# Rescheduling the attention broadcast, its consumers and the exponential, with a matching PSUM bank reassignment, in a hand-synchronised five-engine graph-attention and layernorm pipeline

A Trainium2 kernel in raw Bass, reviewed for correctness before it was run.

## The reference

~~~python
import numpy as np
import jax
import jax.numpy as jnp
def _softmax(x, axis=-1):
    return jax.nn.softmax(x, axis=axis)
def _gelu(x):
    return jax.nn.gelu(x, approximate=True)
def _silu(x):
    return jax.nn.silu(x)
def _sigmoid(x):
    return jax.nn.sigmoid(x)
def _layernorm(x, axis=-1, eps=1e-05):
    m = jnp.mean(x, axis=axis, keepdims=True)
    v = jnp.var(x, axis=axis, keepdims=True)
    return (x - m) / jnp.sqrt(v + eps)
def _scatter_add(tgt, idx, src, axis=0):
    return tgt.at[idx].add(src)
def _segment_sum(src, seg, n):
    return jax.ops.segment_sum(src, seg, n)
kernel_name = 'mk_adj_resnorm_d2_adj_r2_c2de1d'
def setup_inputs(seed: int=0):
    np.random.seed(seed)
    _w = jnp.asarray
    def _rec_inputs():
        import jax
        import jax.numpy as jnp
        _gk = jax.random.key(seed)
        x = 7.22e-05 + 1 * jax.random.normal(jax.random.fold_in(_gk, 1), (128, 64, 512), jnp.float32)
        _a = jax.random.bernoulli(jax.random.fold_in(_gk, 2), 0.0625, (64, 64))
        _a = jnp.logical_or(_a, jnp.swapaxes(_a, -1, -2))
        _a = jnp.logical_or(_a, jnp.eye(64, dtype=bool))
        _af = _a.astype(jnp.float32)
        adj = _af
        return (x, adj)
    x, adj = _rec_inputs()
    def _L0_gnn_setup():
        import jax, jax.numpy as jnp
        import numpy as np
        EPS = 1e-08
        def _row_stochastic_causal(A, causal_mask):
            A = A * causal_mask
            deg = jnp.maximum(A.sum(axis=-1, keepdims=True), EPS)
            return A / deg
        key = jax.random.key(seed)
        k = jax.random.split(key, 5)
        B, N, D = (4, 1024, 512)
        s = 1.0 / np.sqrt(D)
        h = jax.random.normal(k[0], (B, N, D), dtype=jnp.float32)
        W_lang = jax.random.normal(k[1], (D, D), dtype=jnp.float32) * s
        W_grav = jax.random.normal(k[2], (D, D), dtype=jnp.float32) * s
        W_V = jax.random.normal(k[3], (D, D), dtype=jnp.float32) * s
        W_O = jax.random.normal(k[4], (D, D), dtype=jnp.float32) * s
        causal_mask = jnp.tril(jnp.ones((N, N), dtype=jnp.float32))
        gate_logit = jnp.zeros((), jnp.float32)
        log_sigma = jnp.zeros((), jnp.float32)
        return {'h': h, 'causal_mask': causal_mask, 'W_lang': W_lang, 'W_grav': W_grav, 'W_V': W_V, 'W_O': W_O, 'gate_logit': gate_logit, 'log_sigma': log_sigma}
    _L0_gnn_all = _L0_gnn_setup()
    _L0_gnn_in = {k: v for k, v in _L0_gnn_all.items() if k in ('W_lang', 'W_grav', 'W_V', 'W_O', 'gate_logit', 'log_sigma')}
    del _L0_gnn_all
    def _L1_gnn_setup():
        import jax, jax.numpy as jnp
        import numpy as np
        DIM = 199
        K_HOP = 3
        def _khop_support(n, k):
            A = np.eye(n, dtype=np.float64)
            idx = np.arange(n)
            A[idx, (idx + 1) % n] = 1.0
            A[(idx + 1) % n, idx] = 1.0
            S = np.linalg.matrix_power(A, k)
            return (S > 0).astype(np.float32)
        key = jax.random.key(seed)
        kx, kk = jax.random.split(key)
        batch, n, f = (128, DIM, 512)
        x = jax.random.normal(kx, (batch, n, f), dtype=jnp.float32)
        support = jnp.asarray(_khop_support(n, K_HOP))
        limit = float(np.sqrt(6.0 / (n + n)))
        kernel = jax.random.uniform(kk, (n, n), minval=-limit, maxval=limit, dtype=jnp.float32)
        bias = jnp.zeros((f,), dtype=jnp.float32)
        return {'x': x, 'support': support, 'kernel': kernel, 'bias': bias}
    _L1_gnn_all = _L1_gnn_setup()
    _L1_gnn_in = {k: v for k, v in _L1_gnn_all.items() if k in ('bias',)}
    del _L1_gnn_all
    return {'x': x, 'adj': adj, 'L0_gnn_W_lang': _L0_gnn_in['W_lang'], 'L0_gnn_W_grav': _L0_gnn_in['W_grav'], 'L0_gnn_W_V': _L0_gnn_in['W_V'], 'L0_gnn_W_O': _L0_gnn_in['W_O'], 'L0_gnn_gate_logit': _L0_gnn_in['gate_logit'], 'L0_gnn_log_sigma': _L0_gnn_in['log_sigma'], 'L1_gnn_bias': _L1_gnn_in['bias']}
def reference(x, adj, L0_gnn_W_lang, L0_gnn_W_grav, L0_gnn_W_V, L0_gnn_W_O, L0_gnn_gate_logit, L0_gnn_log_sigma, L1_gnn_bias):
    import jax
    import jax.numpy as jnp
    def _L0_gnn_ref(h, causal_mask, W_lang, W_grav, W_V, W_O, gate_logit, log_sigma):
        import jax, jax.numpy as jnp
        import numpy as np
        EPS = 1e-08
        def _row_stochastic_causal(A, causal_mask):
            A = A * causal_mask
            deg = jnp.maximum(A.sum(axis=-1, keepdims=True), EPS)
            return A / deg
        z_l = jnp.einsum('bnd,ed->bne', h, W_lang)
        z_g = jnp.einsum('bnd,ed->bne', h, W_grav)
        v = jnp.einsum('bnd,ed->bne', h, W_V)
        N = h.shape[-2]
        not_eye = 1.0 - jnp.eye(N, dtype=h.dtype)
        zn = z_l / jnp.maximum(jnp.linalg.norm(z_l, axis=-1, keepdims=True), EPS)
        A_l = jnp.maximum(jnp.einsum('bnd,bmd->bnm', zn, zn), 0.0) * not_eye
        sq = jnp.sum(z_g * z_g, axis=-1, keepdims=True)
        d2 = jnp.maximum(sq + jnp.swapaxes(sq, -1, -2) - 2.0 * jnp.einsum('bnd,bmd->bnm', z_g, z_g), 0.0)
        sigma = jnp.exp(log_sigma)
        A_g = jnp.exp(-d2 / (2.0 * sigma * sigma)) * not_eye
        K_l = _row_stochastic_causal(A_l, causal_mask)
        K_g = _row_stochastic_causal(A_g, causal_mask)
        w_l = jax.nn.sigmoid(gate_logit)
        K = w_l * K_l + (1.0 - w_l) * K_g
        out = jnp.einsum('bnm,bmd->bnd', K, v)
        return jnp.einsum('bnd,ed->bne', out, W_O)
    def _L1_gnn_ref(x, support, kernel, bias):
        import jax, jax.numpy as jnp
        import numpy as np
        DIM = 199
        K_HOP = 3
        def _khop_support(n, k):
            A = np.eye(n, dtype=np.float64)
            idx = np.arange(n)
            A[idx, (idx + 1) % n] = 1.0
            A[(idx + 1) % n, idx] = 1.0
            S = np.linalg.matrix_power(A, k)
            return (S > 0).astype(np.float32)
        W = support * kernel
        out = jnp.einsum('bnf,nm->bmf', x, W)
        out = out + bias
        return out
    x = _layernorm(x + _L0_gnn_ref(x, adj, L0_gnn_W_lang, L0_gnn_W_grav, L0_gnn_W_V, L0_gnn_W_O, L0_gnn_gate_logit, L0_gnn_log_sigma), axis=-1)
    x = _layernorm(x + _L1_gnn_ref(x, adj, adj, L1_gnn_bias), axis=-1)
    return x
_drawn_inputs = setup_inputs
def setup_inputs(seed=0):
    import zlib
    import numpy as np
    out = dict(_drawn_inputs(seed))
    spreads = {'L1_gnn_bias': (0.0, 0.1)}
    factors = {}
    for name, (base, spread) in spreads.items():
        noise = np.random.default_rng([zlib.crc32(name.encode()), seed]).standard_normal(out[name].shape)
        drawn = base * np.exp(spread * noise) if base else spread * noise
        out[name] = jnp.asarray(drawn.astype(out[name].dtype))
    for name, factor in factors.items():
        out[name] = (out[name] * factor).astype(out[name].dtype)
    return out
~~~

## The kernel before

This version deadlocked:

~~~text
DeadlockException: Deadlock detected!
simulate(): machine quiescent with 15 timeline(s) still parked — deadlock:
  core 0 I-1891: parked on SemWait { wait: SyncWait { sync_type: semaphore, id: 127, ant_name: Some("proj_filled"), wait_mode: sem_ge_reg, wait_value: None, wait_reg: Some("Activation_tmp_1888") }, receive_overhead_ns: 8 }
  core 0 I-2386: parked on SemWait { wait: SyncWait { sync_type: semaphore, id: 128, ant_name: Some("proj_hi"), wait_mode: sem_ge_reg, wait_value: None, wait_reg: Some("DVE_tmp_2383") }, receive_overhead_ns: 7 }
  core 0 I-3095: parked on SemWait { wait: SyncWait { sync_type: semaphore, id: 143, ant_name: Some("stat1"), wait_mode: sem_ge_reg, wait_value: None, wait_reg: Some("Pool_tmp_3092") }, receive_overhead_ns: 35 }
  core 0 I-3096: parked on DeviceAcquire { device: Engine { engine: Pool, component: WAIT_STAGE }, role: OTHER, parts: DeviceParts { mask: 65535, mode: 0 } }
  core 0 I-3306: parked on SemWait { wait: SyncWait { sync_type: semaphore, id: 126, ant_name: Some("hT_lo_ready"), wait_mode: sem_ge_reg, wait_value: None, wait_reg: Some("SP_tmp_92") }, receive_overhead_ns: 0 }
  core 0 I-3321: parked on DeviceAcquire { device: Engine { engine: Activation, component: WAIT_STAGE }, role: OTHER, parts: DeviceParts { mask: 65535, mode: 0 } }
  core 0 I-3327: parked on DeviceAcquire { device: Engine { engine: DVE, component: WAIT_STAGE }, role: OTHER, parts: DeviceParts { mask: 65535, mode: 0 } }
[cut]
~~~

~~~python
from contextlib import ExitStack
import concourse.bass as bass
from concourse import mybir
GRAPHS, NODES, DIM = 128, 64, 512
PART = 128
TOKENS = GRAPHS * NODES
BLOCK = 512
NB = TOKENS // BLOCK
TPB = BLOCK // PART
DC = DIM // PART
TRI = DC * (DC + 1) // 2
FILLS = 2 * DC + TPB
RING = 4
EPS = 1e-8
LN_EPS = 1e-5
(SUM_A, SUM_B, DIAG, SQ, SQ_MAX, GRAV_ROWS, DIAG_R, COS_ROWS, DIST, COS, A_LANG, A_GRAV, DEG,
 DEG_MAX, DEG_INV, FACTOR, SCALED, K_A, K_B) = range(1, 20)
ATTN_STEPS = 19
def tri(i, j):
    return (i * DC - i * (i - 1) // 2 + (j - i)) * PART
def build(nc, x, xT, adj, w_lang, w_grav, w_v, w_oT, gate, log_sigma, bias, consts, out):
    fp32, fp32r = mybir.dt.float32, mybir.dt.float32r
    ALU, ACT, AX = mybir.AluOpType, mybir.ActivationFunctionType, mybir.AxisListType
    x_blk = x.rearrange("(s t p) d -> s p t d", t=TPB, p=PART)
    out_blk = out.rearrange("(s t p) d -> s p t d", t=TPB, p=PART)
    with ExitStack() as ctx:
        def sb(name, shape, dt=fp32):
            return ctx.enter_context(nc.sbuf_tensor(name, shape, dt))
        def sem(name):
            return ctx.enter_context(nc.semaphore(name))
        h = sb("h", [PART, TPB, DIM])
        hT = sb("hT", [PART, DC, BLOCK])
        hT_hi = [sb(f"hT_hi{p}", [PART, DC, BLOCK], fp32r) for p in range(2)]
        hT_lo = [sb(f"hT_lo{p}", [PART, DC, BLOCK], fp32r) for p in range(2)]
        UT_hi = sb("UT_hi", [PART, DC, 2, BLOCK], fp32r)
        UT_lo = sb("UT_lo", [PART, DC, 2, BLOCK], fp32r)
        y_hi = sb("y_hi", [PART, TPB, DIM], fp32r)
        y_lo = sb("y_lo", [PART, TPB, DIM], fp32r)
        U_hi = [sb(f"U_hi{w}", [PART, TRI * PART], fp32r) for w in range(2)]
        U_lo = [sb(f"U_lo{w}", [PART, TRI * PART], fp32r) for w in range(2)]
        MT_hi = sb("MT_hi", [PART, DC, DIM], fp32r)
        MT_lo = sb("MT_lo", [PART, DC, DIM], fp32r)
        PT = sb("PT", [PART, TPB, 2, PART])
        S = sb("S", [PART, 2, TPB, NODES])
        D = sb("D", [PART, 2, TPB, NODES])
        K = sb("K", [PART, TPB, PART])
        KT_hi = sb("KT_hi", [PART, TPB, PART], fp32r)
        KT_lo = sb("KT_lo", [PART, TPB, PART], fp32r)
        r = sb("r", [PART, TPB, DIM])
        h1_hi = sb("h1_hi", [PART, TPB, DIM], fp32r)
        h1_lo = sb("h1_lo", [PART, TPB, DIM], fp32r)
        o = sb("o", [PART, TPB, DIM])
        w_stage = sb("w_stage", [PART, DC, DIM])
        W1 = sb("W1", [PART, PART])
        W1_hi = sb("W1_hi", [PART, PART], fp32r)
        W1_lo = sb("W1_lo", [PART, PART], fp32r)
        cst = sb("cst", [PART, 2 * PART + NODES])
        ident = cst[:, 0:PART]
        same = cst[:, PART:2 * PART]
        eye = cst[:, 2 * PART:2 * PART + NODES]
        adj2 = sb("adj2", [PART, NODES])
        mask = sb("mask", [PART, NODES])
        bias_b = sb("bias_b", [PART, DIM])
        scal = sb("scal", [PART, 2])
        gain = sb("gain", [PART, 2, TPB])
        wtmp = sb("wtmp", [PART, 4])
        neg_c = sb("neg_c", [PART, 1])
        sq = sb("sq", [PART, 2, TPB])
        rq = sb("rq", [PART, TPB])
        rn = sb("rn", [PART, TPB])
        deg = sb("deg", [PART, 2, TPB])
        minus_half = sb("minus_half", [PART, TPB])
        minus_one = sb("minus_one", [PART, TPB])
        ln_eps = sb("ln_eps", [PART, TPB])
        st = [sb(f"st{n}", [PART, TPB, 6]) for n in range(2)]
        mv = [sb(f"mv{n}", [PART, TPB, 2]) for n in range(2)]
        var_e = [sb(f"var_e{n}", [PART, TPB]) for n in range(2)]
        rstd = [sb(f"rstd{n}", [PART, TPB]) for n in range(2)]
        neg_m = [sb(f"neg_m{n}", [PART, TPB]) for n in range(2)]
        shift = [sb(f"shift{n}", [PART, TPB]) for n in range(2)]
        ring = [ctx.enter_context(nc.psum_tensor(f"ring{b}", [PART, BLOCK], fp32))
                for b in range(RING)]
        lowp = ctx.enter_context(nc.psum_tensor("lowp", [PART, TPB, 2, PART], fp32))
        highp = ctx.enter_context(nc.psum_tensor("highp", [PART, TPB, 2, PART], fp32))
        low2 = lowp[:, :, :, :].rearrange("p (b t) w n -> p b (t w n)", b=2)
        high2 = highp[:, :, :, :].rearrange("p (b t) w n -> p b (t w n)", b=2)
        bcast = low2[:, 0, :].rearrange("p (w t n) -> p w t n", w=2, t=TPB)
        mix_bank = [low2[:, 1, :], high2[:, 0, :], high2[:, 1, :], low2[:, 1, :]]
        KTp = high2[:, 1, :].rearrange("p (t n) -> p t n", t=TPB)
        w_loaded = [sem(f"w_loaded{n}") for n in range(4 * DC)]
        small_loaded = sem("small_loaded")
        hT_loaded = sem("hT_loaded")
        h_loaded = sem("h_loaded")
        out_stored = sem("out_stored")
        w_hi_ready = sem("w_hi_ready")
        w_lo_ready = sem("w_lo_ready")
        act_setup = sem("act_setup")
        dve_setup = sem("dve_setup")
        pool_setup = sem("pool_setup")
        hT_hi_ready = sem("hT_hi_ready")
        hT_lo_ready = sem("hT_lo_ready")
        proj_filled = sem("proj_filled")
        proj_hi = sem("proj_hi")
        proj_lo = sem("proj_lo")
        gram_filled = sem("gram_filled")
        gram_taken = sem("gram_taken")
        pt_filled = sem("pt_filled")
        attn_step = sem("attn_step")
        rnorm_ready = sem("rnorm_ready")
        bcast_filled = sem("bcast_filled")
        exp_ready = sem("exp_ready")
        kt_filled = sem("kt_filled")
        kt_hi_ready = sem("kt_hi_ready")
        kt_lo_ready = sem("kt_lo_ready")
        ky_filled = sem("ky_filled")
        ky_taken = sem("ky_taken")
        stat = [sem(f"stat{n}") for n in range(2)]
        ln_step = [sem(f"ln_step{n}") for n in range(2)]
        h1_ready = sem("h1_ready")
        h1_lo_ready = sem("h1_lo_ready")
        mix_filled = sem("mix_filled")
        mix_taken = sem("mix_taken")
        out_ready = sem("out_ready")
        SMALL_LOADS = 6
        w_raw = [r, o, h, w_stage]
        w_hi = [UT_hi[:, :, 0, :], UT_hi[:, :, 1, :], y_hi[:, :, :], h1_hi[:, :, :]]
        w_lo = [UT_lo[:, :, 0, :], UT_lo[:, :, 1, :], y_lo[:, :, :], h1_lo[:, :, :]]
        def ge(eng, semaphore, value):
            if not isinstance(value, int) or value > 0:
                eng.wait_ge(semaphore, value)
        def live(s, back):
            return not isinstance(s, int) or 0 <= s - back < NB
        def pipeline(eng, iteration):
            iteration(0, 0)
            iteration(1, 1)
            with eng.Fori(1, NB // 2 - 1) as i:
                iteration(2 * i, 0)
                iteration(2 * i + 1, 1)
            for s in range(NB - 2, NB + 2):
                iteration(s, s % 2)
        block = ctx.enter_context(nc.Block())
        @block.sync
        def _(sp):
            def load_weight(n, w):
                for c in range(DC):
                    sp.dma_start(w_raw[n][:, c, :], w[c * PART:(c + 1) * PART, :])\
                        .then_inc(w_loaded[n * DC + c], 16)
            load_weight(0, w_lang)
            load_weight(1, w_grav)
            load_weight(2, w_v)
            load_weight(3, w_oT)
            sp.dma_start(hT[:, :, :], xT[0]).then_inc(hT_loaded, 16)
            sp.dma_start(cst[:, :], consts).then_inc(small_loaded, 16)
            for g in range(2):
                sp.dma_start(adj2[g * NODES:(g + 1) * NODES, :], adj).then_inc(small_loaded, 16)
            sp.dma_start(bias_b[:, :], bias.to_broadcast([PART, DIM])).then_inc(small_loaded, 16)
            sp.dma_start(scal[:, 0:1], gate.to_broadcast([PART, 1])).then_inc(small_loaded, 16)
            sp.dma_start(scal[:, 1:2], log_sigma.to_broadcast([PART, 1])).then_inc(small_loaded, 16)
            sp.wait_ge(hT_lo_ready, 1)
            sp.dma_start(hT[:, :, :], xT[1]).then_inc(hT_loaded, 16)
            def iteration(s, p):
                if live(s, -2):
                    sp.wait_ge(hT_lo_ready, s + 2)
                    sp.dma_start(hT[:, :, :], xT[s + 2]).then_inc(hT_loaded, 16)
                if live(s, 2):
                    sp.wait_ge(out_ready, TPB * (s - 1))
                    sp.dma_start(out_blk[s - 2], o[:, :, :]).then_inc(out_stored, 16)
                if live(s, 0):
                    if isinstance(s, int) and s == 0:
                        sp.wait_ge(w_lo_ready, 3 * DC)
                    else:
                        sp.wait_ge(ky_taken, TPB * s)
                    sp.dma_start(h[:, :, :], x_blk[s]).then_inc(h_loaded, 16)
            pipeline(sp, iteration)
            sp.wait_ge(out_stored, 16 * NB)
        @block.tensor
        def _(pe):
            def three_pass(dst, terms, done, start=True, stop=True):
                last = None
                for n, (a_hi, a_lo, b_hi, b_lo) in enumerate(terms):
                    pe.matmul(dst, a_hi, b_hi, start=(start and n == 0), stop=False)
                    pe.matmul(dst, a_hi, b_lo, start=False, stop=False)
                    last = pe.matmul(dst, a_lo, b_hi, start=False, stop=(stop and n == len(terms) - 1))
                if done is not None:
                    last.then_inc(done, 1)
            fill = 0
            for k in range(DC):
                pe.wait_ge(w_lo_ready, k + 1)
                for i in range(DC):
                    sl = slice(i * PART, (i + 1) * PART)
                    three_pass(ring[i][:, 0:DIM - i * PART],
                               [(UT_hi[:, k, 0, sl], UT_lo[:, k, 0, sl],
                                 UT_hi[:, k, 0, i * PART:], UT_lo[:, k, 0, i * PART:])],
                               proj_filled if k == DC - 1 else None, start=(k == 0), stop=(k == DC - 1))
            fill = DC
            for w in range(1, 2):
                for i in range(DC):
                    ge(pe, proj_lo, fill - RING + 1)
                    terms = []
                    for k in range(DC):
                        sl = slice(i * PART, (i + 1) * PART)
                        terms.append((UT_hi[:, k, w, sl], UT_lo[:, k, w, sl],
                                      UT_hi[:, k, w, i * PART:], UT_lo[:, k, w, i * PART:]))
                    if i == 0:
                        pe.wait_ge(w_lo_ready, DC * (w + 1))
                    three_pass(ring[fill % RING][:, 0:DIM - i * PART], terms, proj_filled)
                    fill += 1
            pe.wait_ge(w_lo_ready, 4 * DC)
            for i in range(DC):
                ge(pe, proj_lo, fill - RING + 1)
                sl = slice(i * PART, (i + 1) * PART)
                three_pass(ring[fill % RING][:, :],
                           [(y_hi[:, k, sl], y_lo[:, k, sl], h1_hi[:, k, :], h1_lo[:, k, :])
                            for k in range(DC)], proj_filled)
                fill += 1
            def project(s, p, w, j):
                n = w * DC + j
                ge(pe, proj_lo, FILLS * (s + 1) + n - RING + 1)
                three_pass(ring[n % RING][:, :],
                           [(U_hi[w][:, tri(i, j):tri(i, j) + PART], U_lo[w][:, tri(i, j):tri(i, j) + PART],
                             hT_hi[p][:, i, :], hT_lo[p][:, i, :]) for i in range(j + 1)], proj_filled)
            def value_tile(s, p, t):
                n = 2 * DC + t
                ge(pe, proj_lo, FILLS * (s + 1) + n - RING + 1)
                sl = slice(t * PART, (t + 1) * PART)
                three_pass(ring[n % RING][:, :],
                           [(hT_hi[p][:, c, sl], hT_lo[p][:, c, sl], MT_hi[:, c, :], MT_lo[:, c, :])
                            for c in range(DC)], proj_filled)
            def gram_tile(s, p, t):
                sl = slice(t * PART, (t + 1) * PART)
                three_pass(lowp[:, t, :, :],
                           [(hT_hi[p][:, j, sl], hT_lo[p][:, j, sl], UT_hi[:, j, :, sl], UT_lo[:, j, :, sl])
                            for j in range(DC)], gram_filled if t == TPB - 1 else None)
            def attend_tile(k, t):
                if t == 0:
                    pe.wait_ge(kt_lo_ready, k + 1)
                if t >= 2:
                    pe.wait_ge(ky_taken, TPB * k + t - 1)
                three_pass(high2[:, t % 2, :],
                           [(KT_hi[:, t, :], KT_lo[:, t, :], y_hi[:, t, :], y_lo[:, t, :])], ky_filled)
            def iteration(s, p):
                cur, prev = live(s, 0), live(s, 1)
                if cur:
                    pe.wait_ge(hT_lo_ready, s + 1)
                    for j in range(DC):
                        project(s, p, 0, j)
                    for j in range(DC - 1):
                        project(s, p, 1, j)
                if prev:
                    pe.wait_ge(attn_step, ATTN_STEPS * (s - 1) + K_B)
                    ge(pe, mix_taken, TPB * (s - 1))
                    for t in range(TPB):
                        last = pe.transpose(KTp[:, t, :], K[:, t, :], ident)
                    last.then_inc(kt_filled, 1)
                if cur:
                    project(s, p, 1, DC - 1)
                    pe.wait_ge(proj_lo, FILLS * (s + 1) + 2 * DC)
                    gram_tile(s, p, 0)
                    gram_tile(s, p, 1)
                if prev:
                    attend_tile(s - 1, 0)
                if cur:
                    gram_tile(s, p, 2)
                if prev:
                    attend_tile(s - 1, 1)
                if cur:
                    gram_tile(s, p, 3)
                if prev:
                    attend_tile(s - 1, 2)
                    attend_tile(s - 1, 3)
                if cur:
                    value_tile(s, p, 0)
                    pe.wait_ge(gram_taken, s + 1)
                    ge(pe, ky_taken, TPB * s)
                    for t in range(TPB):
                        for w in range(2):
                            last = pe.transpose(highp[:, t, w, :], PT[:, t, w, :], ident)
                    last.then_inc(pt_filled, 1)
                    value_tile(s, p, 1)
                    value_tile(s, p, 2)
                    value_tile(s, p, 3)
                    pe.wait_ge(attn_step, ATTN_STEPS * s + DIAG_R)
                    pe.matmul(bcast, same, D[:, :, :, :], start=True, stop=True).then_inc(bcast_filled, 1)
                if prev:
                    for t in range(TPB):
                        pe.wait_ge(h1_lo_ready, TPB * (s - 1) + t + 1)
                        if t == TPB - 1:
                            pe.wait_ge(mix_taken, TPB * (s - 1) + 1)
                        three_pass(mix_bank[t],
                                   [(W1_hi[:, :], W1_lo[:, :], h1_hi[:, t, :], h1_lo[:, t, :])], mix_filled)
            pe.wait_ge(small_loaded, 16 * SMALL_LOADS)
            pe.wait_ge(dve_setup, 9)
            pipeline(pe, iteration)
        @block.scalar
        def _(act):
            def split_weight(n):
                for c in range(DC):
                    act.wait_ge(w_loaded[n * DC + c], 16)
                    act.activation(w_hi[n][:, c, :], w_raw[n][:, c, :], ACT.Copy).then_inc(w_hi_ready, 1)
            def split_hT(k, p):
                act.wait_ge(hT_loaded, 16 * (k + 1))
                act.activation(hT_hi[p][:, :, :], hT[:, :, :], ACT.Copy).then_inc(hT_hi_ready, 1)
            split_weight(0)
            split_weight(1)
            split_weight(2)
            split_hT(0, 0)
            split_weight(3)
            act.wait_ge(small_loaded, 16 * SMALL_LOADS)
            act.activation(wtmp[:, 0:1], scal[:, 0:1], ACT.Exp, scale=-1.0).then_inc(act_setup, 1)
            act.activation(wtmp[:, 1:2], scal[:, 1:2], ACT.Exp, scale=-2.0).then_inc(act_setup, 1)
            fill = 0
            for w in range(2):
                for i in range(DC):
                    act.wait_ge(proj_filled, fill + 1)
                    act.activation(U_hi[w][:, tri(i, i):tri(i, i) + PART], ring[fill % RING][:, 0:PART],
                                   ACT.Copy, scale=0.5).then_inc(act_setup, 1)
                    if i < DC - 1:
                        act.activation(U_hi[w][:, tri(i, i) + PART:tri(i, i) + (DC - i) * PART],
                                       ring[fill % RING][:, PART:DIM - i * PART], ACT.Copy)\
                            .then_inc(act_setup, 1)
                    fill += 1
            for i in range(DC):
                act.wait_ge(proj_filled, fill + 1)
                act.activation(MT_hi[:, i, :], ring[fill % RING][:, :], ACT.Copy).then_inc(act_setup, 1)
                fill += 1
            def take_hi(s, n, dst):
                act.wait_ge(proj_filled, FILLS * (s + 1) + n + 1)
                act.activation(dst, ring[n % RING][:, :], ACT.Copy).then_inc(proj_hi, 1)
            def norm_tile(n, t, dst, src, done):
                act.activation(dst, src, ACT.Identity, bias=shift[n][:, t:t + 1],
                               scale=rstd[n][:, t:t + 1]).then_inc(done, 1)
            def iteration(s, p):
                cur, prev, prev2 = live(s, 0), live(s, 1), live(s, 2)
                def h1_tile(t):
                    if prev:
                        if t == 0:
                            act.wait_ge(ln_step[0], 4 * s)
                        norm_tile(0, t, h1_hi[:, t, :], r[:, t, :], h1_ready)
                        norm_tile(0, t, r[:, t, :], r[:, t, :], h1_ready)
                def take_u(n):
                    if cur:
                        take_hi(s, n, UT_hi[:, n % DC, n // DC, :])
                def take_y(t):
                    if cur:
                        take_hi(s, 2 * DC + t, y_hi[:, t, :])
                take_u(0)
                if prev:
                    act.wait_ge(attn_step, ATTN_STEPS * (s - 1) + DIST)
                    act.activation(S[:, 1, :, :], S[:, 1, :, :], ACT.Exp, scale=neg_c[:, 0:1])\
                        .then_inc(exp_ready, 1)
                for n in range(1, DC):
                    take_u(n)
                if live(s, -1):
                    split_hT(s + 1, 1 - p)
                for n in range(DC, 2 * DC - 1):
                    take_u(n)
                if prev2:
                    act.wait_ge(ln_step[1], 4 * (s - 1))
                    norm_tile(1, 0, o[:, 0, :], o[:, 0, :], out_ready)
                    norm_tile(1, 1, o[:, 1, :], o[:, 1, :], out_ready)
                if prev:
                    act.wait_ge(kt_filled, s)
                    act.activation(KT_hi[:, :, :], KTp, ACT.Copy).then_inc(kt_hi_ready, 1)
                take_u(2 * DC - 1)
                if prev2:
                    norm_tile(1, 2, o[:, 2, :], o[:, 2, :], out_ready)
                    norm_tile(1, 3, o[:, 3, :], o[:, 3, :], out_ready)
                if cur:
                    act.wait_ge(gram_filled, s + 1)
                    act.activation(PT[:, :, :, :], lowp[:, :, :, :], ACT.Copy).then_inc(gram_taken, 1)
                take_y(0)
                h1_tile(0)
                take_y(1)
                h1_tile(1)
                h1_tile(2)
                take_y(2)
                h1_tile(3)
                take_y(3)
            act.wait_ge(dve_setup, 9)
            pipeline(act, iteration)
        @block.vector
        def _(dve):
            def split_weight(n):
                for c in range(DC):
                    dve.wait_ge(w_hi_ready, n * DC + c + 1)
                    dve.tensor_tensor(w_lo[n][:, c, :], w_raw[n][:, c, :], w_hi[n][:, c, :].bitcast(fp32),
                                      ALU.subtract).then_inc(w_lo_ready, 1)
            split_weight(0)
            split_weight(1)
            split_weight(2)
            dve.wait_ge(small_loaded, 16 * SMALL_LOADS)
            dve.wait_ge(pool_setup, 3)
            dve.tensor_tensor(mask[:, :], adj2[:, :], eye, ALU.mult).then_inc(dve_setup, 1)
            dve.wait_ge(dve_setup, 1)
            dve.tensor_tensor(mask[:, :], adj2[:, :], mask[:, :], ALU.subtract).then_inc(dve_setup, 1)
            dve.tensor_tensor(adj2[:, :], adj2[:, :], adj2[:, :], ALU.mult).then_inc(dve_setup, 1)
            dve.wait_ge(dve_setup, 3)
            for g in range(2):
                rows = slice(g * NODES, (g + 1) * NODES)
                dve.tensor_tensor(W1[rows, rows], adj2[rows, :], cst[rows, 2 * PART:2 * PART + NODES],
                                  ALU.add).then_inc(dve_setup, 1)
            dve.wait_ge(dve_setup, 5)
            dve.tensor_copy(W1_hi[:, :], W1[:, :]).then_inc(dve_setup, 1)
            dve.wait_ge(dve_setup, 6)
            dve.tensor_tensor(W1_lo[:, :], W1[:, :], W1_hi[:, :].bitcast(fp32), ALU.subtract)\
                .then_inc(dve_setup, 1)
            split_weight(3)
            dve.wait_ge(act_setup, 2)
            dve.tensor_scalar(neg_c[:, :], wtmp[:, 1:2], -0.5, None, ALU.mult).then_inc(dve_setup, 1)
            dve.tensor_scalar(wtmp[:, 2:3], wtmp[:, 0:1], 1.0, None, ALU.add).then_inc(dve_setup, 1)
            dve.wait_ge(dve_setup, 9)
            dve.reciprocal(wtmp[:, 3:4], wtmp[:, 2:3]).then_inc(dve_setup, 1)
            dve.wait_ge(dve_setup, 10)
            dve.tensor_copy(gain[:, 0, :], wtmp[:, 3:4].to_broadcast([PART, TPB])).then_inc(dve_setup, 1)
            dve.wait_ge(dve_setup, 11)
            dve.tensor_scalar(gain[:, 1, :], gain[:, 0, :], -1.0, 1.0, ALU.mult, ALU.add)\
                .then_inc(dve_setup, 1)
            fill, taken = 0, 2
            for w in range(2):
                for i in range(DC):
                    taken += 1 + (i < DC - 1)
                    dve.wait_ge(act_setup, taken)
                    diag = slice(tri(i, i), tri(i, i) + PART)
                    last = dve.scalar_tensor_tensor(U_lo[w][:, diag], ring[fill % RING][:, 0:PART], 0.5,
                                                    U_hi[w][:, diag].bitcast(fp32), ALU.mult, ALU.subtract)
                    if i < DC - 1:
                        rest = slice(tri(i, i) + PART, tri(i, i) + (DC - i) * PART)
                        last = dve.tensor_tensor(U_lo[w][:, rest], ring[fill % RING][:, PART:DIM - i * PART],
                                                 U_hi[w][:, rest].bitcast(fp32), ALU.subtract)
                    last.then_inc(proj_lo, 1)
                    fill += 1
            for i in range(DC):
                taken += 1
                dve.wait_ge(act_setup, taken)
                dve.tensor_tensor(MT_lo[:, i, :], ring[fill % RING][:, :], MT_hi[:, i, :].bitcast(fp32),
                                  ALU.subtract).then_inc(proj_lo, 1)
                fill += 1
            def take_lo(s, n, dst, hi):
                dve.wait_ge(proj_hi, FILLS * s + n + 1)
                dve.tensor_tensor(dst, ring[n % RING][:, :], hi.bitcast(fp32), ALU.subtract)\
                    .then_inc(proj_lo, 1)
            eye_b = eye.unsqueeze(1).to_broadcast([PART, 2 * TPB, NODES])
            eye_t = eye.unsqueeze(1).to_broadcast([PART, TPB, NODES])
            mask_t = mask[:, :].unsqueeze(1).to_broadcast([PART, TPB, NODES])
            def over_cols(v):
                return v.unsqueeze(2).to_broadcast([PART, v.shape[1], NODES])
            S_all = S[:, :, :, :].rearrange("p w t n -> p (w t) n")
            D_all = D[:, :, :, :].rearrange("p w t n -> p (w t) n")
            sq_all = sq[:, :, :].rearrange("p w t -> p (w t)")
            deg_all = deg[:, :, :].rearrange("p w t -> p (w t)")
            gain_all = gain[:, :, :].rearrange("p w t -> p (w t)")
            def iteration(s, p):
                cur, prev, prev2 = live(s, 0), live(s, 1), live(s, 2)
                def attn(k, step):
                    dve.wait_ge(attn_step, ATTN_STEPS * k + step)
                def take_u(n):
                    if cur:
                        take_lo(s, n, UT_lo[:, n % DC, n // DC, :], UT_hi[:, n % DC, n // DC, :])
                def take_y(t):
                    if cur:
                        take_lo(s, 2 * DC + t, y_lo[:, t, :], y_hi[:, t, :])
                def statistics(n, t, src):
                    dve.bn_stats(st[n][:, t, :], src).then_inc(stat[n], 1)
                def aggregate(n):
                    for t in range(TPB):
                        dve.bn_aggr(mv[n][:, t, :], st[n][:, t, :]).then_inc(stat[n], 1)
                def add_bias(t):
                    if prev2:
                        if t == 0:
                            ge(dve, out_stored, 16 * (s - 2))
                        dve.wait_ge(mix_filled, TPB * (s - 2) + t + 1)
                        dve.tensor_tensor(o[:, t, :], mix_bank[t], bias_b[:, :], ALU.add)\
                            .then_inc(mix_taken, 1)
                def out_statistics(t):
                    if prev2:
                        dve.wait_ge(mix_taken, TPB * (s - 2) + t + 1)
                        statistics(1, t, o[:, t, :])
                take_u(0)
                if prev:
                    dve.wait_ge(bcast_filled, s)
                    attn(s - 1, COS_ROWS)
                    dve.tensor_tensor(S[:, 1, :, :], bcast[:, 1, :, :], S[:, 1, :, :], ALU.add)\
                        .then_inc(attn_step, 1)
                    dve.tensor_tensor(S[:, 0, :, :], bcast[:, 0, :, :], S[:, 0, :, :], ALU.mult)\
                        .then_inc(attn_step, 1)
                add_bias(0)
                add_bias(1)
                add_bias(2)
                take_u(1)
                if prev:
                    attn(s - 1, COS)
                    dve.scalar_tensor_tensor(S[:, 0, :, :], S[:, 0, :, :], 0.0, mask_t, ALU.max, ALU.mult)\
                        .then_inc(attn_step, 1)
                add_bias(3)
                take_u(2)
                if prev:
                    dve.wait_ge(exp_ready, s)
                    dve.scalar_tensor_tensor(S[:, 1, :, :], S[:, 1, :, :], 1.0, mask_t, ALU.min, ALU.mult)\
                        .then_inc(attn_step, 1)
                    attn(s - 1, A_GRAV)
                    dve.reduce_sum(deg_all, S_all, AX.X).then_inc(attn_step, 1)
                    attn(s - 1, DEG)
                    dve.tensor_scalar(deg_all, deg_all, EPS, None, ALU.max).then_inc(attn_step, 1)
                    attn(s - 1, DEG_MAX)
                    dve.reciprocal(deg_all, deg_all).then_inc(attn_step, 1)
                    attn(s - 1, DEG_INV)
                    dve.tensor_tensor(deg_all, deg_all, gain_all, ALU.mult).then_inc(attn_step, 1)
                    attn(s - 1, FACTOR)
                    dve.tensor_tensor(S_all, S_all, over_cols(deg_all), ALU.mult).then_inc(attn_step, 1)
                    attn(s - 1, SCALED)
                    for g in range(2):
                        rows = slice(g * NODES, (g + 1) * NODES)
                        dve.tensor_tensor(K[rows, :, rows], S[rows, 0, :, :], S[rows, 1, :, :], ALU.add)\
                            .then_inc(attn_step, 1)
                take_u(3)
                out_statistics(0)
                out_statistics(1)
                take_u(4)
                out_statistics(2)
                out_statistics(3)
                if prev2:
                    dve.wait_ge(stat[1], 2 * TPB * (s - 2) + TPB)
                take_u(5)
                if prev2:
                    aggregate(1)
                take_u(6)
                if prev:
                    dve.wait_ge(kt_hi_ready, s)
                    dve.tensor_tensor(KT_lo[:, :, :], KTp, KT_hi[:, :, :].bitcast(fp32), ALU.subtract)\
                        .then_inc(kt_lo_ready, 1)
                take_u(7)
                if prev:
                    dve.wait_ge(h_loaded, 16 * s)
                    for t in range(TPB):
                        dve.wait_ge(ky_filled, TPB * (s - 1) + t + 1)
                        dve.tensor_tensor(r[:, t, :], high2[:, t % 2, :], h[:, t, :], ALU.add)\
                            .then_inc(ky_taken, 1)
                        if t >= 1:
                            dve.wait_ge(ky_taken, TPB * (s - 1) + t)
                            statistics(0, t - 1, r[:, t - 1, :])
                    dve.wait_ge(ky_taken, TPB * s)
                    statistics(0, TPB - 1, r[:, TPB - 1, :])
                    dve.wait_ge(stat[0], 2 * TPB * (s - 1) + TPB)
                take_y(0)
                if prev:
                    aggregate(0)
                if cur:
                    dve.wait_ge(pt_filled, s + 1)
                    for g in range(2):
                        rows = slice(g * NODES, (g + 1) * NODES)
                        dve.tensor_tensor(S[rows, :, :, :].rearrange("p w t n -> p t w n"),
                                          highp[rows, :, :, rows], PT[rows, :, :, rows], ALU.add)\
                            .then_inc(attn_step, 1)
                    attn(s, SUM_B)
                    dve.tensor_tensor(D_all, S_all, eye_b, ALU.mult).then_inc(attn_step, 1)
                    attn(s, DIAG)
                    dve.reduce_sum(sq_all, D_all, AX.X).then_inc(attn_step, 1)
                    attn(s, SQ)
                    dve.tensor_scalar(rq[:, :], sq[:, 0, :], EPS * EPS, None, ALU.max)\
                        .then_inc(attn_step, 1)
                    dve.scalar_tensor_tensor(S[:, 1, :, :], S[:, 1, :, :], -2.0, over_cols(sq[:, 1, :]),
                                             ALU.mult, ALU.add).then_inc(attn_step, 1)
                take_y(1)
                take_y(2)
                if cur:
                    dve.wait_ge(rnorm_ready, s + 1)
                    dve.tensor_tensor(D[:, 0, :, :], eye_t, over_cols(rn[:, :]), ALU.mult)\
                        .then_inc(attn_step, 1)
                    dve.tensor_tensor(S[:, 0, :, :], S[:, 0, :, :], over_cols(rn[:, :]), ALU.mult)\
                        .then_inc(attn_step, 1)
                take_y(3)
            pipeline(dve, iteration)
        @block.gpsimd
        def _(pool):
            pool.memset(W1[:, :], 0.0).then_inc(pool_setup, 1)
            pool.memset(K[:, :, :], 0.0).then_inc(pool_setup, 1)
            pool.memset(minus_half[:, :], -0.5).then_inc(pool_setup, 1)
            pool.memset(minus_one[:, :], -1.0).then_inc(pool_setup, 1)
            pool.memset(ln_eps[:, :], LN_EPS).then_inc(pool_setup, 1)
            pool.wait_ge(pool_setup, 5)
            def split_hT(k, p):
                pool.wait_ge(hT_hi_ready, k + 1)
                pool.tensor_tensor(hT_lo[p][:, :, :], hT[:, :, :], hT_hi[p][:, :, :].bitcast(fp32),
                                   ALU.subtract).then_inc(hT_lo_ready, 1)
            def norm_factors(n, k):
                pool.wait_ge(stat[n], 2 * TPB * (k + 1))
                pool.tensor_tensor(var_e[n][:, :], mv[n][:, :, 1], ln_eps[:, :], ALU.add)\
                    .then_inc(ln_step[n], 1)
                pool.tensor_tensor(neg_m[n][:, :], mv[n][:, :, 0], minus_one[:, :], ALU.mult)\
                    .then_inc(ln_step[n], 1)
                pool.wait_ge(ln_step[n], 4 * k + 2)
                pool.tensor_tensor(rstd[n][:, :], var_e[n][:, :], minus_half[:, :], ALU.pow)\
                    .then_inc(ln_step[n], 1)
                pool.wait_ge(ln_step[n], 4 * k + 3)
                pool.tensor_tensor(shift[n][:, :], neg_m[n][:, :], rstd[n][:, :], ALU.mult)\
                    .then_inc(ln_step[n], 1)
            def iteration(s, p):
                cur, prev, prev2 = live(s, 0), live(s, 1), live(s, 2)
                def h1_rest(t):
                    if prev:
                        pool.wait_ge(h1_ready, 2 * (TPB * (s - 1) + t + 1))
                        pool.tensor_tensor(h1_lo[:, t, :], r[:, t, :], h1_hi[:, t, :].bitcast(fp32),
                                           ALU.subtract).then_inc(h1_lo_ready, 1)
                if prev2:
                    norm_factors(1, s - 2)
                if live(s, -1):
                    split_hT(s + 1, 1 - p)
                if prev:
                    norm_factors(0, s - 1)
                h1_rest(0)
                if cur:
                    pool.wait_ge(attn_step, ATTN_STEPS * s + SQ_MAX)
                    pool.tensor_tensor(rn[:, :], rq[:, :], minus_half[:, :], ALU.pow)\
                        .then_inc(rnorm_ready, 1)
                h1_rest(1)
                h1_rest(2)
                h1_rest(3)
            split_hT(0, 0)
            pipeline(pool, iteration)
def kernel(x, adj, L0_gnn_W_lang, L0_gnn_W_grav, L0_gnn_W_V, L0_gnn_W_O, L0_gnn_gate_logit,
           L0_gnn_log_sigma, L1_gnn_bias):
    import numpy as np
    import concourse.bacc as bacc
    from concourse.bass_utils import run_bass_kernel_spmd
    x = np.ascontiguousarray(x).reshape(TOKENS, DIM)
    same = np.zeros((PART, PART), np.float32)
    for g in range(PART // NODES):
        same[g * NODES:(g + 1) * NODES, g * NODES:(g + 1) * NODES] = 1.0
    arrays = {
        "x": x,
        "xT": np.ascontiguousarray(x.reshape(NB, BLOCK, DC, PART).transpose(0, 3, 2, 1)),
        "adj": np.ascontiguousarray(adj),
        "w_lang": np.ascontiguousarray(L0_gnn_W_lang),
        "w_grav": np.ascontiguousarray(L0_gnn_W_grav),
        "w_v": np.ascontiguousarray(L0_gnn_W_V),
        "w_oT": np.ascontiguousarray(np.asarray(L0_gnn_W_O).T),
        "gate": np.asarray(L0_gnn_gate_logit).reshape(1, 1),
        "log_sigma": np.asarray(L0_gnn_log_sigma).reshape(1, 1),
        "bias": np.ascontiguousarray(L1_gnn_bias).reshape(1, DIM),
        "consts": np.concatenate(
            [np.eye(PART, dtype=np.float32), same,
             np.concatenate([np.eye(NODES, dtype=np.float32)] * (PART // NODES))], axis=1),
    }
    nc = bacc.Bacc("TRN2", target_bir_lowering=False, num_devices=1)
    aps = {n: nc.dram_tensor(n, a.shape, mybir.dt.from_np(a.dtype), kind="ExternalInput").ap()
           for n, a in arrays.items()}
    aps["out"] = nc.dram_tensor("out", (TOKENS, DIM), mybir.dt.float32, kind="ExternalOutput").ap()
    build(nc, **aps)
    res = run_bass_kernel_spmd(nc, [arrays], core_ids=[0])
    return res.results[0]["out"].reshape(GRAPHS, NODES, DIM)
~~~

## The change

The kernel runs 16 blocks of 512 tokens through graph attention, layernorm, an adjacency mix and a second layernorm, software-pipelined over the engines with hand-placed semaphores. The change breaks the earlier deadlock, in which the fourth mix tile waited for a bias add that belongs to the next trip. That tile now goes to the bank that held the row broadcast. The two vector operations that read the broadcast, and the exponential behind them, move to the end of the same trip so that the bank is free in time.

~~~diff
--- before.py
+++ after.py
@@ -84,9 +84,9 @@
         highp = ctx.enter_context(nc.psum_tensor("highp", [PART, TPB, 2, PART], fp32))
         low2 = lowp[:, :, :, :].rearrange("p (b t) w n -> p b (t w n)", b=2)
         high2 = highp[:, :, :, :].rearrange("p (b t) w n -> p b (t w n)", b=2)
         bcast = low2[:, 0, :].rearrange("p (w t n) -> p w t n", w=2, t=TPB)
-        mix_bank = [low2[:, 1, :], high2[:, 0, :], high2[:, 1, :], low2[:, 1, :]]
+        mix_bank = [low2[:, 1, :], high2[:, 0, :], high2[:, 1, :], low2[:, 0, :]]
         KTp = high2[:, 1, :].rearrange("p (t n) -> p t n", t=TPB)
         w_loaded = [sem(f"w_loaded{n}") for n in range(4 * DC)]
         small_loaded = sem("small_loaded")
         hT_loaded = sem("hT_loaded")
@@ -283,10 +283,10 @@
                     pe.matmul(bcast, same, D[:, :, :, :], start=True, stop=True).then_inc(bcast_filled, 1)
                 if prev:
                     for t in range(TPB):
                         pe.wait_ge(h1_lo_ready, TPB * (s - 1) + t + 1)
-                        if t == TPB - 1:
-                            pe.wait_ge(mix_taken, TPB * (s - 1) + 1)
+                        if t == TPB - 1 and cur:
+                            pe.wait_ge(attn_step, ATTN_STEPS * s + COS)
                         three_pass(mix_bank[t],
                                    [(W1_hi[:, :], W1_lo[:, :], h1_hi[:, t, :], h1_lo[:, t, :])], mix_filled)
             pe.wait_ge(small_loaded, 16 * SMALL_LOADS)
             pe.wait_ge(dve_setup, 9)
@@ -343,12 +343,8 @@
                 def take_y(t):
                     if cur:
                         take_hi(s, 2 * DC + t, y_hi[:, t, :])
                 take_u(0)
-                if prev:
-                    act.wait_ge(attn_step, ATTN_STEPS * (s - 1) + DIST)
-                    act.activation(S[:, 1, :, :], S[:, 1, :, :], ACT.Exp, scale=neg_c[:, 0:1])\
-                        .then_inc(exp_ready, 1)
                 for n in range(1, DC):
                     take_u(n)
                 if live(s, -1):
                     split_hT(s + 1, 1 - p)
@@ -375,8 +371,12 @@
                 h1_tile(2)
                 take_y(2)
                 h1_tile(3)
                 take_y(3)
+                if cur:
+                    act.wait_ge(attn_step, ATTN_STEPS * s + DIST)
+                    act.activation(S[:, 1, :, :], S[:, 1, :, :], ACT.Exp, scale=neg_c[:, 0:1])\
+                        .then_inc(exp_ready, 1)
             act.wait_ge(dve_setup, 9)
             pipeline(act, iteration)
         @block.vector
         def _(dve):
@@ -475,15 +475,8 @@
                     if prev2:
                         dve.wait_ge(mix_taken, TPB * (s - 2) + t + 1)
                         statistics(1, t, o[:, t, :])
                 take_u(0)
-                if prev:
-                    dve.wait_ge(bcast_filled, s)
-                    attn(s - 1, COS_ROWS)
-                    dve.tensor_tensor(S[:, 1, :, :], bcast[:, 1, :, :], S[:, 1, :, :], ALU.add)\
-                        .then_inc(attn_step, 1)
-                    dve.tensor_tensor(S[:, 0, :, :], bcast[:, 0, :, :], S[:, 0, :, :], ALU.mult)\
-                        .then_inc(attn_step, 1)
                 add_bias(0)
                 add_bias(1)
                 add_bias(2)
                 take_u(1)
@@ -568,8 +561,15 @@
                         .then_inc(attn_step, 1)
                     dve.tensor_tensor(S[:, 0, :, :], S[:, 0, :, :], over_cols(rn[:, :]), ALU.mult)\
                         .then_inc(attn_step, 1)
                 take_y(3)
+                if cur:
+                    dve.wait_ge(bcast_filled, s + 1)
+                    attn(s, COS_ROWS)
+                    dve.tensor_tensor(S[:, 1, :, :], bcast[:, 1, :, :], S[:, 1, :, :], ALU.add)\
+                        .then_inc(attn_step, 1)
+                    dve.tensor_tensor(S[:, 0, :, :], bcast[:, 0, :, :], S[:, 0, :, :], ALU.mult)\
+                        .then_inc(attn_step, 1)
             pipeline(dve, iteration)
         @block.gpsimd
         def _(pool):
             pool.memset(W1[:, :], 0.0).then_inc(pool_setup, 1)
~~~

## The check

The check is the build for the chip, then a run in the instruction-level simulator with its race detector on. The run must end, and the outputs must be finite and agree with the reference within bounds. The ways it can end:

A. it passes
B. a data race: two accesses to the same memory (SBUF, PSUM or DRAM) that nothing orders, a PSUM bank conflict among them
C. a semaphore race: a wait that different increments can meet, or an increment or clear that is not ordered with a wait and can change what the wait sees
D. deadlock or hang: instructions wait on each other for ever, whether the build finds the cycle, the simulator stops, or the run times out
E. NaN or inf turns up in an output or on the way
F. wrong values: finite, but they differ from the reference by more than the check allows
G. a read of memory that was never written or still holds another tile's data, or an access out of bounds
H. the build refuses the kernel: no space, an operand or instruction that the hardware rules do not allow, or a check of the builder such as low-precision accumulation
I. the chip stops the program with an error

## The review, before the run

**Deadlock (highest risk).** Formerly PE in trip s waited for `mix_taken` from DVE trip s+1, and that trip opens with `take_u(0)`, which needs PE trip s+1. The new wait is `pe.wait_ge(attn_step, ATTN_STEPS * s + COS)`.
- DVE reaches COS in trip s after `take_y(3)` and `bcast_filled`. PE issues value tile 3 and the broadcast before any mix tile.
- ACT reaches `take_y(3)` through `h1_tile`, which needs `ln_step[0]` = 4s. Pool produces that from `aggregate(0)`, which DVE runs after `take_y(0)`. None of this needs a mix tile.
- ACT's exponential waits for DIST in the same trip. DVE's `exp_ready` wait for s comes in the next trip. No cycle.
- Trip 2 onward: `add_bias` needs PE trip s-1 and store s-3. `aggregate(1)` needs only `take_u(5)`. ACT's `ln_step[1]` wait follows its `split_hT`. SP's three waits are all met inside trip s.
- Tail: at s=16 `cur` is false, so the COS wait is skipped and no increment is missing. At s=17 only the bias add, second layernorm and store run.

**Counts.** DVE alone increments `attn_step`, still 19 per block in the declared order: 1–8, then DIST 9 and COS 10 in trip s, then 11–19 in trip s+1. `exp_ready` is s+1 after ACT trip s, and DVE waits for s in trip s. `mix_filled` and `mix_taken` rise by 4 per block, `stat` by 8, `ln_step` by 4, `proj_lo` by 12 after 12 in setup. The final `out_stored` is 16·16 = 256.

**Low bank 0 (least trust).** It serves gram tiles 0–1, `bcast` and mix tile 3.
- Gram to ACT copy to `bcast`: PE waits for `gram_taken` s+1.
- `bcast` to DIST/COS to mix 3: the new COS wait.
- Mix 3 to `add_bias(3)` to the next gram: `ge(pe, mix_taken, TPB * (s - 1))` precedes the gram tiles.
- At s=16, the K_B wait for block 15 implies COS, and `mix_taken` 60 covers the previous mix 3.

**Other banks.** Mix 0 uses low bank 1, freed by `gram_taken`. Mix 1 and 2 use the high banks, whose PT sums precede the DIAG_R wait. While DVE reads `bcast`, PE's mix tiles write only low bank 1 and the high banks. The K transpose and attend tiles are guarded by `mix_taken`, `kt_lo_ready` and `ky_taken`. Every mix group opens with `start=True` and covers 512 columns.

**S and D.** The exponential writes `S[:, 1]` after DIST while COS touches only `S[:, 0]`. A_GRAV waits for `exp_ready`, A_LANG for COS. The next SUM follows K_B through `kt_filled` and `pt_filled`. D is rewritten only after DVE has seen `bcast_filled`.

**Reused SBUF.**
- `o`: rewritten after `out_stored` 16(s-2).
- `h`: reloaded after `ky_taken` 4s.
- `r` and `h1`: PE consumes `h1_lo_ready` before the fills that release the next writers.
- `mv`: DVE passes `rnorm_ready`, which Pool issues after its reads. At s=17, `mix_filled` through `h1_lo_ready` covers it.
- `rstd[1]`: in the tail, `out_stored` orders Pool's rewrite after ACT's reads.
- `hT` halves: ACT's `proj_filled` waits order the overwrite after PE's last use.

**Shapes and numerics.** Dynamic indices stay in range: `xT[s+2]` reaches at most 15 in the loop, and `out_blk[s-2]` starts at 0. `U` plus its transpose rebuilds WᵀW, because the diagonal blocks are halved. Clamping the exponential at 1 equals clamping d2 at 0. `W1 = adj² + I` holds the residual, and the gains are w and 1-w. Empty rows divide by EPS, as in the reference. K's off-diagonal blocks are memset. No uninitialised read was found.

**Residual doubt.** The blocked run stopped at trip 2, so the bias add, second layernorm and dynamic stores have not been exercised. By reading, they are ordered and correct.

A 0.83, B 0.05, C 0.02, D 0.03, E 0.01, F 0.03, G 0.01, H 0.01, I 0.01.
Forecast: A.

## The result

The version passed the check.

## Why

**The old cycle.** In PE's program the mix loop of trip 1 precedes the projections of trip 2. In DVE's program `take_u(0)` of trip 2 precedes `add_bias(0)`, which frees the first mix tile. The old wait `pe.wait_ge(mix_taken, TPB * (s - 1) + 1)` asked at s = 1 for `mix_taken` 1.

That increment lay behind DVE's wait for `proj_hi` 25, ACT's wait for `proj_filled` 37, and PE's trip-2 projection. After setup and two trips PE has given only 12 + 24 = 36. The blocked run shows ACT parked on `proj_filled` and DVE on `proj_hi`, both with register waits, so inside the loop. PE's own line is not among those printed.

**The new wait.** In PE's trip s the order is value tile 3, broadcast, then the mix tiles. In DVE's trip s it is `take_y(3)`, then the wait for `bcast_filled`, then DIST and COS. PE's wait `ATTN_STEPS * s + COS` is therefore met by work that needs no mix tile of that trip.

Moving only the bank would not have done. With DIST and COS left behind the next `take_u(0)`, PE's wait for COS would again be a wait for a later trip (not run). Moving only the vector work, with tile 3 still sharing a bank with tile 0, would keep the old cycle (not run).

**Which step.** DVE's increments put DIST ninth and COS tenth. DIST reads `bcast[:, 1]` and COS reads `bcast[:, 0]`. A wait for DIST would let mix tile 3 overwrite the bank while COS might still be reading it, a PSUM race (not run).

**The last mix.** `attn_step` ends at 16 · 19 = 304. At s = 16 the COS value would be 314, so without `and cur` PE would wait for ever (not run). No broadcast is issued in that trip. The earlier K_B wait already asks for 304, which implies that COS of block 15 is done.

**Low bank 0 afterwards.** Mix tile 3 is read by `add_bias(3)` in the next trip. `ge(pe, mix_taken, TPB * (s - 1))` stands before the K transposes and the gram tiles of that trip, and asks for every bias add of the block. It is met: `add_bias(3)` follows `take_u(1)` on DVE, and PE has issued seven projections before the wait. Before the change this line guarded tiles 0 to 2 and the old tile 3; now it also covers the new bank.

**The exponential.** On ACT it follows `take_y(3)`, and on DVE DIST follows its own `take_y(3)`. Placed before ACT's `take_y(3)`, it would wait for DIST while DVE waited for the `proj_hi` behind it (not run). It changes only `S[:, 1]`. COS uses `S[:, 0]`, and A_GRAV waits for `exp_ready`, so each half of S has one order.

**What the evidence does not settle.** One pass shows that the run ended, raised no race and matched within bounds. It does not show the error margin, other inputs, or which guards have slack. No run shows parts of the change alone.

## On a chip

The Trainium skill's "PSUM — Partial Sum Buffer" page says that two engines on one bank and quadrant at once raise an error and damage data; the semaphores in the code keep PE and DVE apart on low bank 0, but no chip run is shown. Its "ScalarE: Activation LUTs" page gives a measured error of up to 165 ULP for exp, and nothing shown says how closely the simulator follows that, or the chip's fp32r matmuls and GpSimd's `pow`.

## The review in hindsight

The forecast was right. The deciding step placed PE's new wait and DVE's COS in the order of one trip: "DVE reaches COS in trip s after `take_y(3)` and `bcast_filled`. PE issues value tile 3 and the broadcast before any mix tile." It then followed all uses of low bank 0 (gram, broadcast, mix 3, next gram) and treated s = 16 separately, where the new wait is skipped.

It did not write out the numbers of the old cycle (37 against 36) or of the skipped wait (314 against 304), which would have made both points checkable at a glance. The list of reused SBUF buffers states its orders with few quoted lines. Neither changed the outcome. Its remaining doubt, that the bias add and the second layernorm had never run, was fair: the blocked run could not reach them.

## What to carry to other kernels

When a wait closes a cycle across pipeline trips, write each engine's program order for the trip and check that the increment waited for stands before anything that needs the waiter's later work. Moving a tile to another PSUM bank means checking that bank's whole chain again: the last reader before the new writer, and the next writer after its reader. Wait until every read of a bank is done, on each engine that reads it, not just the first. Count each new wait in the first and last trips, where its producer may not run.
